# A change to a kernel

A Trainium2 kernel in raw Bass. Each change is traced through the code before it is run; then its result is given, and at the end why.

## The inputs

From the reference program:

~~~python
kernel_name = 'mk_perceiver_d1_seqx_r2_171e0f'
~~~

The reference program's inputs, by name, type and shape:

~~~text
x: float32 [16, 64, 512]
ctx_1024: float32 [16, 1601, 512]
L0_xattn_Wq: float32 [512, 512]
L0_xattn_Wk: float32 [512, 512]
L0_xattn_Wv: float32 [512, 512]
L0_xattn_Wp: float32 [512, 512]
L0_xattn_bp: float32 [512]
L0_attn_Wq: float32 [512, 512]
L0_attn_bq: float32 [512]
L0_attn_Wk: float32 [512, 512]
L0_attn_bk: float32 [512]
L0_attn_Wv: float32 [512, 512]
L0_attn_bv: float32 [512]
L0_attn_Wo: float32 [512, 512]
L0_attn_bo: float32 [512]
L0_ffn_W_fc: float32 [2048, 512]
L0_ffn_W_proj: float32 [512, 2048]
~~~

## The kernel

This version passes the check below. Parts that the changes do not touch are left out, as marked.

~~~python
import numpy as np
import concourse.bass as bass
from concourse import mybir
from contextlib import ExitStack
F32 = mybir.dt.float32
F32R = mybir.dt.float32r
ALU = mybir.AluOpType
ACT = mybir.ActivationFunctionType
AX = mybir.AxisListType
B, N, M, D = 16, 64, 1601, 512
H, DH = 16, 32
FF = 2048
P = 128
DC = D // P
MP = M + M % 2
TOK = B * N
TT = TOK // P
JT = -(-M // P)
# ... lines 19 to 23 left out
NBLK = H * DH // P
HB = P // DH
HQ = HB * N
# ... lines 27 to 48 left out
    at = place(unit) - RING
# ... lines 50 to 52 left out
def three_passes(pe, out, left, right):
    for c in range(DC):
        for n, (a, b) in enumerate(((0, 0), (1, 0), (0, 1))):
            mm = pe.matmul(out, left(a, c), right(b, c),
# ... lines 57 to 68 left out
        self.rows = raw[:, 0:DC * TOK]
        self.w_raw = raw[:, DC * TOK:DC * TOK + DC * D].rearrange("p (c e) -> p c e", c=DC)
        self.att = parts[:, :, 0:DC * TOK].rearrange("p s (c t) -> p s c t", c=DC)
        self.w_out = parts[:, :, DC * TOK:DC * TOK + DC * D].rearrange("p s (c e) -> p s c e", c=DC)
    def quarter(self, q):
        at, w = kchunk(q)
        return self.raw[:, DC * at:DC * (at + w)].rearrange("p (c m) -> p c m", c=DC)
    def part(self, s, q):
        at, w = kchunk(q)
        return self.parts[:, s, :, at:at + w]
class Shared:
    def __init__(self, nc, ctx, context):
        sb = lambda n, s, d=F32: ctx.enter_context(nc.sbuf_tensor(n, s, d))
        sem = lambda n: ctx.enter_context(nc.semaphore(n))
# ... lines 83 to 87 left out
def prologue(nc, x, yT, wq, wk, wv, q_dram, sh, ident, ones):
    ctx = ExitStack()
    with ctx:
        sb = lambda n, s, d=F32: ctx.enter_context(nc.sbuf_tensor(n, s, d))
        sem = lambda n: ctx.enter_context(nc.semaphore(n))
        HALF = TT // 2
# ... lines 94 to 104 left out
        ps = [ctx.enter_context(nc.psum_tensor(f"p_ps{i}", [P, 512], F32)) for i in range(4)]
# ... lines 106 to 108 left out
        xt_ps, xt_ok, q_ps, q_ok, q_out = sem("p_xt_ps"), sem("p_xt_ok"), sem("p_q_ps"), sem("p_q_ok"), sem("p_q_out")
        w_hi = sem("p_w_hi")
        block = ctx.enter_context(nc.Block())
        @block.sync
        def _(sp):
            for half in range(2):
                at = slice(half * HALF * P, (half + 1) * HALF * P)
                sp.dma_start(x_rows[:, half * HALF:(half + 1) * HALF],
                             x[at].rearrange("(t p) d -> p t d", p=P)).then_inc(x_in[half], 16)
            sp.dma_start(wq_sb[:], wq.rearrange("(c p) e -> p c e", p=P)).then_inc(wq_in, 16)
            for q in range(KC):
                at, w = kchunk(q)
                sp.dma_start(y.raw[:, DC * at:DC * (at + w)], yT[0, :, DC * at:DC * (at + w)]).then_inc(sh.y_in[q], 16)
            for n, w in enumerate((wk, wv)):
                sp.dma_start(wraw[:, n], w.rearrange("(c p) e -> p c e", p=P)).then_inc(w_in[n], 16)
            for i in range(NBLK):
                sp.wait_ge(q_ok, 2 * i + 2)
                sp.dma_start(q_dram[:, i, :], qs[:, i]).then_inc(q_out, 16)
            sp.wait_ge(q_out, 16 * NBLK)
# ... lines 128 to 136 left out
        def _(dve):
            for t in range(TT):
                if t % HALF == 0:
                    dve.wait_ge(x_in[t // HALF], 16)
# ... lines 141 to 150 left out
            dve.tensor_tensor(ve[:, 3, :], ve[:, 2, :], ve[:, 2, :], ALU.mult).then_inc(ln_step, 1)
            dve.wait_ge(ln_step, step + 3)
            dve.tensor_tensor(ve[:, 4, :], ve[:, 3, :], ve[:, 0, :], ALU.mult).then_inc(ln_step, 1)
            dve.wait_ge(ln_step, step + 4)
            dve.tensor_scalar(ve[:, 3, :], ve[:, 4, :], -0.5, 1.5, ALU.mult, ALU.add).then_inc(ln_step, 1)
            dve.wait_ge(ln_step, step + 5)
            dve.tensor_tensor(ve[:, 4, :], ve[:, 2, :], ve[:, 3, :], ALU.mult).then_inc(ln_step, 1)
            dve.wait_ge(ln_step, step + 6)
            for t in range(TT):
                dve.tensor_scalar(x_rows[:, t, :], x_rows[:, t, :], mv[:, t, 0:1], ve[:, 4, t:t + 1],
                                  ALU.subtract, ALU.mult).then_inc(xn_ok, 1)
            for q in range(KC):
                dve.wait_ge(sh.y_hi_ok, q + 1)
                dve.tensor_tensor(y.part(1, q), y.quarter(q), y.part(0, q).bitcast(F32),
                                  ALU.subtract).then_inc(sh.y_lo_ok, 1)
# ... lines 166 to 169 left out
        def _(act):
            act.wait_ge(ln_step, 2 * TT + 1)
            act.activation(ve[:, 1, :], ve[:, 0, :], ACT.Sqrt).then_inc(root_ok, 1)
            for t in range(TT):
                act.wait_ge(xt_ps, t + 1)
                act.activation(xnT[:, :, t * P:(t + 1) * P],
                               ps[t % 4][:].rearrange("p (c q) -> p c q", c=DC), ACT.Copy).then_inc(xt_ok, 1)
            def weights(n):
                act.wait_ge(w_in[n], 16)
                act.activation((sh.wk_s, sh.wv_s)[n][:, 0], wraw[:, n], ACT.Copy).then_inc(w_hi, 1)
            def high(q):
                act.wait_ge(sh.y_in[q], 16)
                act.activation(y.part(0, q), y.quarter(q), ACT.Copy).then_inc(sh.y_hi_ok, 1)
            for n in range(NQ):
                i, half = n // 2, n % 2
                act.wait_ge(q_ps, n + 1)
                act.activation(qs[:, i, half * 512:half * 512 + 512], ps[n % 4][:], ACT.Copy).then_inc(q_ok, 1)
# ... lines 187 to 191 left out
        def _(pe):
            pe.wait_ge(ident_ok, 2)
            for t in range(TT):
# ... lines 195 to 197 left out
                for c in range(DC):
                    mm = pe.transpose(ps[t % 4][:, c * P:(c + 1) * P], x_rows[:, t, c * P:(c + 1) * P], ident[:])
                mm.then_inc(xt_ps, 1)
            pe.wait_ge(wq_in, 16)
            pe.wait_ge(xt_ok, TT)
            for n in range(NQ):
                i, half = n // 2, n % 2
                if n >= 4:
                    pe.wait_ge(q_ok, n - 3)
                for c in range(DC):
                    mm = pe.matmul(ps[n % 4][:], wq_sb[:, c, i * P:(i + 1) * P],
                                   xnT[:, c, half * 512:half * 512 + 512], start=(c == 0), stop=(c == DC - 1))
                mm.then_inc(q_ps, 1)
def cross_attention(nc, yT, q_dram, o_dram, wp, sh, ident, ones):
    ctx = ExitStack()
    with ctx:
        sb = lambda n, s, d=F32: ctx.enter_context(nc.sbuf_tensor(n, s, d))
        sem = lambda n: ctx.enter_context(nc.semaphore(n))
        y, k_sb = sh.context, sh.k_sb
        y_in, y_hi_ok, y_lo_ok = sh.y_in, sh.y_hi_ok, sh.y_lo_ok
        v_sb = sb("v_sb", [P, JT, D])
        q_sb = sb("q_sb", [P, NBLK, N])
        prob = sb("prob", [P, NBLK, JT, HQ])
# ... lines 221 to 226 left out
        s_ps = ctx.enter_context(nc.psum_tensor("s_ps", [P, HB, 512], F32))
        small_ps = ctx.enter_context(nc.psum_tensor("small_ps", [P, 512], F32))
        turned, spread = small_ps[:, 0:HQ], small_ps[:, HQ:2 * HQ]
        o_ps, total_ps = small_ps[:, 0:N], small_ps[:, N:2 * N]
        full, act_out, dve_out = sem("ring_full"), sem("ring_act_out"), sem("ring_dve_out")
        q_in, s_full, s_out = sem("q_in"), sem("s_full"), sem("s_out")
        tree, turn_ok, peak_ok, diag_ok = sem("tree"), sem("turn_ok"), sem("peak_ok"), sem("diag_ok")
        spread_ok, row_ok, sub_ok, exp_ok = sem("spread_ok"), sem("row_ok"), sem("sub_ok"), sem("exp_ok")
        sum_step, pv_ok, rec_ok, o_out, o_stored = (sem("sum_step"), sem("pv_ok"), sem("rec_ok"), sem("o_out"),
                                                    sem("o_stored"))
        wp_in, o_back, out_hi = sem("wp_in"), sem("o_back"), sem("out_hi")
# ... lines 238 to 250 left out
        def _(sp):
# ... lines 252 to 256 left out
            def load_q(batch):
                sp.dma_start(q_sb[:], q_dram[:, :, bass.ds(batch * N, N)]).then_inc(q_in, 16)
            def store(batch):
                sp.wait_ge(o_out, NBLK * (batch + 1))
                sp.dma_start(o_dram[:, :, bass.ds(batch * N, N)], o_sb[:]).then_inc(o_stored, 16)
            load_q(0)
            with sp.Fori(0, B - 1) as b:
                for q in range(KC):
                    sp.wait_ge(y_lo_ok, KC * b + q + 1)
                    load(b + 1, q)
                sp.wait_ge(s_full, 2 * NBLK * (b + 1))
                load_q(b + 1)
                store(b)
            sp.wait_ge(y_lo_ok, KC * B)
            sp.dma_start(y.w_raw, wp.rearrange("(c p) e -> p c e", p=P)).then_inc(wp_in, 16)
            sp.wait_ge(o_stored, 16 * (B - 1))
            sp.dma_start(o_raw[:, :, 0:STORED], o_dram).then_inc(o_back, 16)
        @block.gpsimd
        def _(pool):
            def totals(b, i):
# ... lines 277 to 279 left out
                pool.wait_ge(exp_ok, done + 1)
                pool.tensor_tensor(acc, prob[:, i, 0, :], prob[:, i, 1, :], ALU.add).then_inc(sum_step, 1)
                for t in range(2, JT):
                    if t in (PIECES[1][0], PIECES[2][0]):
                        pool.wait_ge(exp_ok, done + 2 + (t == PIECES[2][0]))
                    pool.wait_ge(sum_step, at + t - 1)
                    m = jtile(t)
                    pool.tensor_tensor(acc[0:m], acc[0:m], prob[0:m, i, t, :], ALU.add).then_inc(sum_step, 1)
# ... lines 288 to 291 left out
        def _(act):
            def key(b, i, c):
# ... lines 294 to 298 left out
                act.activation(k_sb[:, i % 2, at:at + w], bank(unit)[:, 0:w], ACT.Copy).then_inc(act_out, 1)
            def value(b, t):
# ... lines 301 to 303 left out
                act.activation(v_sb[:, t, :], bank(KEYS + t)[:], ACT.Copy).then_inc(act_out, 1)
            def score(b, i, h):
# ... lines 306 to 309 left out
                act.activation(prob[:, i, a:z, :].rearrange("p t (g q) -> p t g q", g=HB),
                               s_ps[:, :, 0:(z - a) * N].rearrange("p g (t q) -> p t g q", q=N),
                               ACT.Copy).then_inc(s_out, 1)
            def peak_row(b, i):
                act.wait_ge(spread_ok, NBLK * b + i + 1)
                act.activation(diag[:].rearrange("p k q -> p (k q)"), spread, ACT.Copy).then_inc(row_ok, 1)
            def exponential(b, i, n):
                act.wait_ge(sub_ok, len(PIECES) * (NBLK * b + i) + n + 1)
                act.activation(piece(i, n), piece(i, n), ACT.Exp, scale=SCALE).then_inc(exp_ok, 1)
            def high(b, q):
                act.wait_ge(y_in[q], 16 * (b + 1))
                act.wait_ge(full, UNITS * (b - 1) + KEYS + LAST_V[q] + 1)
                act.activation(y.part(0, q), y.quarter(q), ACT.Copy).then_inc(y_hi_ok, 1)
# ... lines 323 to 373 left out
            act.activation(y.w_out[:, 0], y.w_raw, ACT.Copy).then_inc(out_hi, 1)
            act.wait_ge(o_back, 16)
            for c in range(DC):
                act.activation(y.att[:, 0, c, 0:STORED], o_raw[:, c, 0:STORED], ACT.Copy).then_inc(out_hi, 1)
            act.wait_ge(o_out, NBLK * B)
            act.activation(y.att[:, 0, :, STORED:TOK], o_sb[:], ACT.Copy).then_inc(out_hi, 1)
        @block.vector
        def _(dve):
            def value(b, t):
# ... lines 383 to 386 left out
                dve.tensor_copy(v_sb[0:m, t, :], bank(KEYS + t)[0:m, :]).then_inc(dve_out, 1)
            def wide(i):
                return fold[:, i::NBLK - i, :]
            def largest(b, i, h):
                at = TREE_N * (NBLK * b + i)
                if h == 0:
                    reached(dve, pv_ok, NBLK * b + i + 1 - NBLK)
                    dve.wait_ge(s_out, 2 * NBLK * b + 2 * i + 1)
                    dve.tensor_tensor(wide(i), prob[:, i, 0:2, :], prob[:, i, 2:4, :], ALU.max).then_inc(tree, 1)
                    dve.wait_ge(tree, at + 1)
                    dve.tensor_tensor(wide(i), wide(i), prob[:, i, 4:6, :], ALU.max).then_inc(tree, 1)
                    return
                dve.wait_ge(s_out, 2 * NBLK * b + 2 * i + 2)
                for n, t in enumerate((6, 8, 10)):
                    dve.wait_ge(tree, at + 2 + n)
                    dve.tensor_tensor(wide(i), wide(i), prob[:, i, t:t + 2, :], ALU.max).then_inc(tree, 1)
# ... lines 403 to 407 left out
            def peaks(b, i):
# ... lines 409 to 413 left out
                dve.tensor_tensor(diag[:], ident[:].unsqueeze(1).broadcast_to((P, 2, P)),
                                  peak[:].unsqueeze(2).broadcast_to((P, 2, P)), ALU.mult).then_inc(diag_ok, 1)
            def subtract(b, i):
                dve.wait_ge(row_ok, NBLK * b + i + 1)
                for n in range(len(PIECES)):
                    dve.tensor_tensor(piece(i, n), piece(i, n), row(n), ALU.subtract).then_inc(sub_ok, 1)
            def output(b, i):
                block = NBLK * b + i
                dve.wait_ge(pv_ok, block + 1)
                dve.reciprocal(rec[:], total_ps).then_inc(rec_ok, 1)
                dve.wait_ge(rec_ok, block + 1)
                if i == 0:
                    reached(dve, o_stored, 16 * b)
                dve.tensor_tensor(o_sb[:, i, :], o_ps, rec[:], ALU.mult).then_inc(o_out, 1)
            def low(b, q):
                dve.wait_ge(y_hi_ok, KC * b + q + 1)
                dve.tensor_tensor(y.part(1, q), y.quarter(q), y.part(0, q).bitcast(F32),
                                  ALU.subtract).then_inc(y_lo_ok, 1)
# ... lines 432 to 488 left out
        def _(pe):
# ... lines 490 to 512 left out
            def scores(b, i, h):
                a, z = half_tiles(h)
                if h == 0:
                    pe.wait_ge(act_out, ACT_N * b + KC * (i + 1))
                    if i == 0:
                        pe.wait_ge(q_in, 16 * (b + 1))
                reached(pe, s_out, 2 * NBLK * b + 2 * i + h)
                for t in range(a, z):
                    for g in range(HB):
                        rows = slice(g * DH, (g + 1) * DH)
                        for side in range(2):
                            at = t * P + side * N
                            mm = pe.matmul(s_ps[side * N:(side + 1) * N, g, (t - a) * N:(t - a + 1) * N],
                                           k_sb[rows, i % 2, at:at + N], q_sb[rows, i, :], start=True, stop=True)
                mm.then_inc(s_full, 1)
            def turn(b, i):
                pe.wait_ge(tree, TREE_N * (NBLK * b + i + 1))
                for k in range(2):
                    mm = pe.transpose(turned[:, k * P:(k + 1) * P], fold[:, i, k * P:(k + 1) * P], ident[:])
                mm.then_inc(turn_ok, 1)
# ... lines 533 to 540 left out
            def weigh(b, i):
# ... lines 542 to 545 left out
                pe.wait_ge(exp_ok, len(PIECES) * (block + 1))
# ... lines 547 to 552 left out
                for g in range(HB):
                    mm = pe.matmul(total_ps[g * DH:(g + 1) * DH, :], ones[:, 0:DH], fold[:, i, g * N:(g + 1) * N],
                                   start=True, stop=True)
                mm.then_inc(pv_ok, 1)
            def batch(b, past):
# ... lines 558 to 565 left out
                scores(b, 0, 0)
                keys(b, 1, 1)
                scores(b, 0, 1)
# ... lines 569 to 573 left out
                for i in (2, 3):
# ... lines 575 to 579 left out
                    turn(b, i - 2)
                    scores(b, i - 1, 0)
                    keys(b, i, 1)
                    spread_peaks(b, i - 2)
                    scores(b, i - 1, 1)
# ... lines 585 to 594 left out
                scores(b, 3, 0)
                turn(b, 2)
                values(b, 1)
                spread_peaks(b, 2)
                scores(b, 3, 1)
# ... lines 600 to 602 left out
                turn(b, 3)
# ... lines 604 to 616 left out
class OutputAndNorm:
    HALF = TT // 2
    def __init__(self, nc, ctx, tag, att, w, x, xnT, rows, ident, bank):
        sb = lambda n, s, d=F32: ctx.enter_context(nc.sbuf_tensor(f"{tag}_{n}", s, d))
        sem = lambda n: ctx.enter_context(nc.semaphore(f"{tag}_{n}"))
        self.att, self.w, self.x, self.xnT, self.ident = att, w, x, xnT, ident
        self.product, self.turn = bank[:4], bank[4:]
        self.xn = rows.rearrange("p (t d) -> p t d", t=TT)
        self.stats, self.mv, self.ve = sb("stats", [P, TT, 6]), sb("mv", [P, TT, 2]), sb("ve", [P, 5, TT])
        self.biased, self.added, self.step, self.var_ok, self.root_ok = (
            sem("biased"), sem("added"), sem("step"), sem("var"), sem("root"))
        self.xn_ok, self.full, self.turned, self.hi_ok, self.lo_ok = (
            sem("xn_ok"), sem("full"), sem("turned"), sem("hi_ok"), sem("lo_ok"))
        self.n = 0
    def pe_products(self, pe, tiles):
        for t in tiles:
            if t >= 4:
                pe.wait_ge(self.added, t - 3)
            three_passes(pe, self.product[t % 4][:], lambda a, c: self.att[:, a, c, t * P:(t + 1) * P],
                         lambda a, c: self.w[:, a, c, :]).then_inc(self.full, 1)
    def pe_turn(self, pe, tiles):
        for t in tiles:
# ... lines 639 to 641 left out
            for c in range(DC):
                mm = pe.transpose(self.turn[t % 4][:, c * P:(c + 1) * P], self.xn[:, t, c * P:(c + 1) * P],
                                  self.ident[:])
            mm.then_inc(self.turned, 1)
    def act_root(self, act, half):
        at = slice(half * self.HALF, (half + 1) * self.HALF)
        act.wait_ge(self.var_ok, half + 1)
        act.activation(self.ve[:, 1, at], self.ve[:, 0, at], ACT.Sqrt).then_inc(self.root_ok, 1)
    def act_high(self, act, tiles):
        for t in tiles:
            act.wait_ge(self.turned, t + 1)
            act.activation(self.xnT[:, 0, :, t * P:(t + 1) * P],
                           self.turn[t % 4][:].rearrange("p (c q) -> p c q", c=DC), ACT.Copy).then_inc(self.hi_ok, 1)
    def dve_low(self, dve, tiles):
        for t in tiles:
            dve.wait_ge(self.hi_ok, t + 1)
            dve.tensor_tensor(self.xnT[:, 1, :, t * P:(t + 1) * P],
                              self.turn[t % 4][:].rearrange("p (c q) -> p c q", c=DC),
                              self.xnT[:, 0, :, t * P:(t + 1) * P].bitcast(F32), ALU.subtract).then_inc(self.lo_ok, 1)
    def dve_add(self, dve, tiles):
        x = self.x
        for t in tiles:
            dve.wait_ge(self.biased, t + 1)
            dve.wait_ge(self.full, t + 1)
            dve.tensor_tensor(x[:, t, :], self.product[t % 4][:], x[:, t, :], ALU.add).then_inc(self.added, 1)
# ... lines 667 to 669 left out
    def dve_norm(self, dve, half):
        mv, ve, step = self.mv, self.ve, self.step
        tiles = range(half * self.HALF, (half + 1) * self.HALF)
        at = slice(half * self.HALF, (half + 1) * self.HALF)
# ... lines 674 to 679 left out
        dve.wait_ge(self.root_ok, half + 1)
        dve.reciprocal(ve[:, 2, at], ve[:, 1, at]).then_inc(step, 1)
        self.n += 1
        for out, a, b in ((3, 2, 2), (4, 3, 0)):
            dve.wait_ge(step, self.n)
            dve.tensor_tensor(ve[:, out, at], ve[:, a, at], ve[:, b, at], ALU.mult).then_inc(step, 1)
            self.n += 1
        dve.wait_ge(step, self.n)
        dve.tensor_scalar(ve[:, 3, at], ve[:, 4, at], -0.5, 1.5, ALU.mult, ALU.add).then_inc(step, 1)
        self.n += 1
        dve.wait_ge(step, self.n)
        dve.tensor_tensor(ve[:, 4, at], ve[:, 2, at], ve[:, 3, at], ALU.mult).then_inc(step, 1)
        self.n += 1
        dve.wait_ge(step, self.n)
        for t in tiles:
            dve.tensor_scalar(self.xn[:, t, :], self.x[:, t, :], mv[:, t, 0:1], ve[:, 4, t:t + 1],
                              ALU.subtract, ALU.mult).then_inc(self.xn_ok, 1)
def output_and_qkv(nc, x, bp, attn_w, attn_b, context, x_sb, xnT, qT, kT, v_sb, ident):
    ctx = ExitStack()
    with ctx:
        sb = lambda n, s, d=F32: ctx.enter_context(nc.sbuf_tensor(n, s, d))
        sem = lambda n: ctx.enter_context(nc.semaphore(n))
        bp_sb, bv_sb, b_col = sb("bp_sb", [P, D]), sb("bv_sb", [P, D]), sb("b_col", [P, 2, NBLK])
        wq_s = sb("awq_s", [P, 2, DC, D], F32R)
        w_qk = sb("aw_raw", [P, 2, DC, D])
        w_raw = [w_qk[:, 0], w_qk[:, 1], context.w_raw]
        att_room = [context.att[:, a].rearrange("p c t -> p (c t)").rearrange("p (s c e) -> p s c e", s=2, c=DC)
                    for a in range(2)]
        w_s = [wq_s[:], *att_room]
        bank = [ctx.enter_context(nc.psum_tensor(f"co_ps{i}", [P, 512], F32)) for i in range(8)]
        norm = OutputAndNorm(nc, ctx, "co", context.att, context.w_out, x_sb, xnT, context.rows, ident, bank)
        x_in, bp_in, b_in, bv_in = [sem(f"x_in{n}") for n in range(4)], sem("bp_in"), sem("b_in"), sem("bv_in")
        w_in = [sem(f"aw_in{n}") for n in range(3)]
        w_hi, w_lo, full, qk_out, v_out = sem("aw_hi"), sem("aw_lo"), sem("qkv_full"), sem("qk_out"), sem("v_out")
        block = ctx.enter_context(nc.Block())
        HALF = OutputAndNorm.HALF
# ... lines 716 to 718 left out
        def _(sp):
            sp.dma_start(bp_sb[:], bp.rearrange("(a d) -> a d", a=1).broadcast_to((P, D))).then_inc(bp_in, 16)
            for n in range(4):
                sp.dma_start(x_sb[:, 2 * n:2 * n + 2], x[2 * n * P:(2 * n + 2) * P].rearrange(
                    "(t p) d -> p t d", p=P)).then_inc(x_in[n], 16)
            for n, w in enumerate(attn_w):
                sp.dma_start(w_raw[n], w.rearrange("(c p) e -> p c e", p=P)).then_inc(w_in[n], 16)
            for n, b in enumerate(attn_b[:2]):
                sp.dma_start(b_col[:, n, :], b).then_inc(b_in, 16)
            sp.dma_start(bv_sb[:], attn_b[2].rearrange("(a d) -> a d", a=1).broadcast_to((P, D))).then_inc(bv_in, 16)
        @block.gpsimd
        def _(pool):
            pool.wait_ge(bp_in, 16)
            for t in range(TT):
                if t % 2 == 0:
                    pool.wait_ge(x_in[t // 2], 16)
                pool.tensor_tensor(x_sb[:, t, :], x_sb[:, t, :], bp_sb[:], ALU.add).then_inc(norm.biased, 1)
        @block.scalar
        def _(act):
            def weights(n):
                act.wait_ge(w_in[n], 16)
                act.activation(w_s[n][:, 0], w_raw[n], ACT.Copy).then_inc(w_hi, 1)
            def units(which):
                for u in which:
                    half, n, i = u // 8, u // 4 % 2, u % 4
                    act.wait_ge(full, u + 1)
                    act.activation((qT, kT)[n][:, i, half * 512:(half + 1) * 512], bank[u % 4][:], ACT.Identity,
                                   bias=b_col[:, n, i:i + 1]).then_inc(qk_out, 1)
            norm.act_root(act, 0)
            weights(0)
            norm.act_high(act, range(HALF))
            norm.act_root(act, 1)
            act.wait_ge(norm.full, TT)
            weights(1)
            act.wait_ge(b_in, 32)
            units(range(EARLY))
            norm.act_high(act, range(HALF, TT))
            weights(2)
            units(range(EARLY, QK))
        @block.vector
        def _(dve):
            def weights(n):
                dve.wait_ge(w_hi, n + 1)
                dve.tensor_tensor(w_s[n][:, 1], w_raw[n], w_s[n][:, 0].bitcast(F32), ALU.subtract).then_inc(w_lo, 1)
            norm.dve_add(dve, range(HALF))
            norm.dve_norm(dve, 0)
            norm.dve_add(dve, range(HALF, HALF + 1))
            weights(0)
            norm.dve_add(dve, range(HALF + 1, TT - 2))
            norm.dve_low(dve, range(HALF))
            norm.dve_add(dve, range(TT - 2, TT))
            norm.dve_norm(dve, 1)
            weights(1)
            norm.dve_low(dve, range(HALF, TT))
            weights(2)
            dve.wait_ge(bv_in, 16)
            for t in range(TT):
                dve.wait_ge(full, QK + t + 1)
                dve.tensor_tensor(v_sb[:, t, :], bank[t % 4][:], bv_sb[:], ALU.add).then_inc(v_out, 1)
        @block.tensor
        def _(pe):
            def units(which):
                for u in which:
                    half, n, i = u // 8, u // 4 % 2, u % 4
                    pe.wait_ge(w_lo, n + 1)
                    pe.wait_ge(norm.lo_ok, HALF * (half + 1))
                    if u < 4:
                        pe.wait_ge(norm.added, HALF + u + 1)
                    else:
                        pe.wait_ge(qk_out, u - 3)
                    three_passes(pe, bank[u % 4][:], lambda a, c: w_s[n][:, a, c, i * P:(i + 1) * P],
                                 lambda a, c: xnT[:, a, c, half * 512:(half + 1) * 512]).then_inc(full, 1)
            norm.pe_products(pe, range(TT - 2))
            norm.pe_turn(pe, range(HALF))
            norm.pe_products(pe, range(TT - 2, TT))
            units(range(EARLY))
            norm.pe_turn(pe, range(HALF, TT))
            units(range(EARLY, QK))
            pe.wait_ge(w_lo, 3)
            for t in range(TT):
                if t < 4:
                    pe.wait_ge(qk_out, QK - 3 + t)
                else:
                    pe.wait_ge(v_out, t - 3)
                three_passes(pe, bank[t % 4][:], lambda a, c: xnT[:, a, c, t * P:(t + 1) * P],
                             lambda a, c: w_s[2][:, a, c, :]).then_inc(full, 1)
def self_attention(nc, qT, kT, v_sb, alibi, wo, context, ident):
    ctx = ExitStack()
    with ctx:
# ... lines 808 to 969 stand in the diff
    STEPS, BETA = 5, 0.9
    GROUPS = [range(0, 4), range(4, 6), range(6, 8)]
    LAST_TILES = GROUPS[-1]
    BANKS = [(0, 1, 2, 3), (0, 1), (2, 3)]
    ALL = len(GROUPS) * FB
    OPS = 3 * (STEPS - 1) + 2
    PER_BLOCK = 3
    RAW, WS, AS, HS, HB = 4, 5, 2, 4, 4
    HALF = OutputAndNorm.HALF
    AHEAD = 2
    EARLY = 1
    ctx = ExitStack()
    with ctx:
        sb = lambda n, s, d=F32: ctx.enter_context(nc.sbuf_tensor(n, s, d))
        sem = lambda n: ctx.enter_context(nc.semaphore(n))
        w_raw = sb("f_raw", [P, RAW, 2 * D])
        w_s = sb("f_w", [P, WS, 2, 2 * D], F32R)
        relu = sb("f_relu", [P, AS, 512])
        sq = sb("f_sq", [P, AS, 512])
        h_s = sb("f_h", [P, HS, 2, 512], F32R)
        bo_sb = sb("bo_sb", [P, D])
        bank = [ctx.enter_context(nc.psum_tensor(f"f_ps{i}", [P, 512], F32)) for i in range(8)]
        h_ps, y_ps = bank[:4], bank[4:]
        norm = OutputAndNorm(nc, ctx, "so", context.att, context.w_out, x_sb, xnT, context.rows, ident, bank)
        y_sb = context.rows.rearrange("p (t d) -> p t d", t=TT)
        acc = context.w_raw
        w_in = [sem(f"f_w_in{n}") for n in range(RAW)]
        state = w_raw[:].rearrange("p r (h d) -> p (r h) d", d=D)
        bo_in = sem("bo_in")
        w_hi, w_lo, h_full, relu_ok, sq_ok, h_hi, h_lo = (sem("f_w_hi"), sem("f_w_lo"), sem("f_h_full"), sem("f_relu"),
                                                          sem("f_sq"), sem("f_h_hi"), sem("f_h_lo"))
        y_part, y_out, spike, done, stored = (sem("f_y_part"), sem("f_y_out"), sem("f_spike"), sem("f_done"),
                                              sem("f_stored"))
        block = ctx.enter_context(nc.Block())
        def tokens(n):
            tiles = GROUPS[n // FB]
            return slice(tiles[0] * P, (tiles[-1] + 1) * P), len(tiles) * P
        @block.sync
        def _(sp):
            sp.dma_start(bo_sb[:], bo.rearrange("(a d) -> a d", a=1).broadcast_to((P, D))).then_inc(bo_in, 16)
            for n in range(ALL):
                if n >= RAW:
                    sp.wait_ge(w_lo, n - RAW + 1)
                sp.dma_start(w_raw[:, n % RAW, :], w_ffn[n % FB]).then_inc(w_in[n % RAW], 16)
            for t in range(TT):
                sp.wait_ge(done, t + 1)
                sp.dma_start(out[t * P:(t + 1) * P, :], x_sb[:, t, :]).then_inc(stored, 16)
            sp.wait_ge(stored, 16 * TT)
        @block.gpsimd
        def _(pool):
            pool.wait_ge(bo_in, 16)
            for t in range(TT):
                pool.tensor_tensor(x_sb[:, t, :], x_sb[:, t, :], bo_sb[:], ALU.add).then_inc(norm.biased, 1)
            for n in range(ALL):
                pool.wait_ge(w_hi, n + 1)
                pool.tensor_tensor(w_s[:, n % WS, 1, :], w_raw[:, n % RAW, :], w_s[:, n % WS, 0, :].bitcast(F32),
                                   ALU.subtract).then_inc(w_lo, 1)
        @block.scalar
        def _(act):
            def weights(n):
                act.wait_ge(w_in[n % RAW], 16 * (n // RAW + 1))
                if n >= WS:
                    act.wait_ge(y_part, n - WS + 1)
                act.activation(w_s[:, n % WS, 0, :], w_raw[:, n % RAW, :], ACT.Copy).then_inc(w_hi, 1)
            norm.act_root(act, 0)
            for n in range(WS - 2):
                weights(n)
            norm.act_high(act, range(HALF))
            norm.act_root(act, 1)
            def high(n):
                w = tokens(n)[1]
                act.wait_ge(sq_ok, n + 1)
                if n >= HS:
                    act.wait_ge(y_part, n - HS + 1)
                act.activation(h_s[:, n % HS, 0, 0:w], sq[:, n % AS, 0:w], ACT.Copy).then_inc(h_hi, 1)
            for n in range(ALL + 1):
                if n == EARLY:
                    norm.act_high(act, range(HALF, TT))
                if n < ALL:
                    w = tokens(n)[1]
# ... lines 1050 to 1053 left out
                if n >= 1:
                    high(n - 1)
                if n % FB == AHEAD - 1 and n >= FB or n == ALL:
                    group = n // FB - 1
                    act.wait_ge(y_part, (group + 1) * FB)
                    for t, k in zip(GROUPS[group], BANKS[group]):
                        act.activation(y_sb[:, t, :], y_ps[k][:], ACT.Copy).then_inc(y_out, 1)
# ... lines 1061 to 1063 left out
        def _(dve):
            def neuron(t, k, acc):
# ... lines 1066 to 1070 left out
                if k == OPS - 1:
                    return dve.scalar_tensor_tensor(x_sb[:, t, :], total, 1.0 / STEPS, x_sb[:, t, :],
                                                    ALU.mult, ALU.add)
                if k % 3 == 1:
                    return dve.scalar_tensor_tensor(charge, old, BETA, y, ALU.mult, ALU.add)
                if k % 3 == 2:
                    return dve.scalar_tensor_tensor(new, old, 1.0, charge, ALU.is_gt, ALU.subtract, reverse1=True)
                return dve.scalar_tensor_tensor(total, new, 1.0, total, ALU.is_gt, ALU.add)
# ... lines 1079 to 1088 left out
            norm.dve_add(dve, range(HALF))
            norm.dve_norm(dve, 0)
            norm.dve_add(dve, range(HALF, TT - 2))
            norm.dve_low(dve, range(HALF))
            norm.dve_add(dve, range(TT - 2, TT))
            norm.dve_norm(dve, 1)
            def square(n):
# ... lines 1096 to 1099 left out
                dve.scalar_tensor_tensor(sq[:, n % AS, 0:w], h_ps[n % HB][:, 0:w], 0.0, relu[:, n % AS, 0:w],
                                         ALU.max, ALU.mult).then_inc(sq_ok, 1)
            def low(n):
                w = tokens(n)[1]
                dve.wait_ge(h_hi, n + 1)
                dve.tensor_tensor(h_s[:, n % HS, 1, 0:w], sq[:, n % AS, 0:w], h_s[:, n % HS, 0, 0:w].bitcast(F32),
                                  ALU.subtract).then_inc(h_lo, 1)
            q = 0
            for n in range(ALL + 1):
# ... lines 1109 to 1111 left out
                if n == EARLY:
                    norm.dve_low(dve, range(HALF, TT))
# ... lines 1114 to 1118 left out
                if n >= 1:
                    low(n - 1)
# ... lines 1121 to 1138 left out
        def _(pe):
            def hidden(n):
# ... lines 1141 to 1146 left out
                if n == 0 or n == FB:
                    pe.wait_ge(norm.lo_ok, TT if n else HALF)
# ... lines 1149 to 1151 left out
            def project(n):
# ... lines 1153 to 1158 left out
                for k, bank in enumerate(BANKS[group]):
                    for m, (a, b) in enumerate(((0, 0), (1, 0), (0, 1))):
                        mm = pe.matmul(y_ps[bank][:], h_s[:, n % HS, a, k * P:(k + 1) * P],
                                       w_s[:, n % WS, b, D:2 * D],
                                       start=(f == 0 and m == 0), stop=(f == FB - 1 and m == 2))
                mm.then_inc(y_part, 1)
            norm.pe_products(pe, range(TT - 2))
            norm.pe_turn(pe, range(HALF))
            norm.pe_products(pe, range(TT - 2, TT))
            for n in range(ALL + AHEAD):
                if n < ALL:
                    hidden(n)
                if n == EARLY:
                    norm.pe_turn(pe, range(HALF, TT))
                if n >= AHEAD:
                    project(n - AHEAD)
def perceiver(nc, x, yT, xwq, xwk, xwv, xwp, xbp, awq, abq, awk, abk, awv, abv, awo, abo, w_ffn, alibi,
              out, q_dram, o_dram):
    ctx = ExitStack()
    with ctx:
        sb = lambda n, s, d=F32: ctx.enter_context(nc.sbuf_tensor(n, s, d))
# ... lines 1180 to 1185 left out
        x_sb = sb("x_sb", [P, TT, D])
        xnT = sb("xnT", [P, 2, DC, TOK], F32R)
        with nc.sbuf_tensor("qT", [P, NBLK, TOK], F32) as qT, nc.sbuf_tensor("kT", [P, NBLK, TOK], F32) as kT:
            v_sb = context.rows.rearrange("p (t d) -> p t d", t=TT)
            output_and_qkv(nc, x, xbp, (awq, awk, awv), (abq, abk, abv), context, x_sb, xnT, qT, kT, v_sb, ident)
            self_attention(nc, qT, kT, v_sb, alibi, awo, context, ident)
        output_and_feed_forward(nc, abo, w_ffn, context, x_sb, xnT, ident, out)
def kernel(x, ctx_1024, L0_xattn_Wq, L0_xattn_Wk, L0_xattn_Wv, L0_xattn_Wp, L0_xattn_bp, L0_attn_Wq, L0_attn_bq,
# ... lines 1194 to 1196 left out
    y = np.zeros((B, D, MP), np.float32)
# ... lines 1198 to 1200 left out
    fc = np.asarray(L0_ffn_W_fc).reshape(FF // P, P, DC, P).transpose(0, 3, 2, 1).reshape(FF // P, P, D)
    proj = np.asarray(L0_ffn_W_proj).T.reshape(FF // P, P, D)
    slopes = np.power(np.float32(2.0), np.linspace(-4.0, -0.3, H, dtype=np.float32))
    bias = -(slopes[:, None] * np.arange(N, dtype=np.float32)[None, :])
    bias = bias.reshape(4, 4, N).transpose(1, 0, 2).reshape(1, H * N)
    def turn(w):
        return np.ascontiguousarray(np.asarray(w).T)
# ... lines 1208 to 1227 left out
~~~

## The check

Each version is built for the chip and then run in the instruction-level simulator with its race detector on. The run must end, and the outputs must be finite and agree with the reference within bounds. A version can fail by a data race, a semaphore race, a deadlock, NaN or inf, wrong values, a read of memory that it has not written, or a refusal by the build. The simulator fills memory that was never written with NaN and refuses most reads of bytes that still belong to an earlier tile. The race detector takes semaphore waits and drains, with what follows from them, as order. Queue order serves between TensorE's matmuls and transposes, except in the row-tile case below; on another engine it does not order a compute instruction's write after an earlier compute instruction's read, whatever the distance. It also counts as data races, when nothing orders them, two engines on one PSUM bank and 32-partition quadrant, reads included; two matmuls from different row tiles of one tiling mode into one bank and quadrant; and two Pool instructions in which different Q7 cores both read or both write the same 16 partitions, the cores being counted from each operand's start partition. A wait on an engine's compute instruction covers its earlier compute instructions. Most reads of SBUF or PSUM bytes last written under another tensor's name are refused, padding included.

## Change 1, to the kernel above

~~~diff
--- before.py
+++ after.py
@@ -808,162 +808,156 @@
         sb = lambda n, s, d=F32: ctx.enter_context(nc.sbuf_tensor(n, s, d))
         sem = lambda n: ctx.enter_context(nc.semaphore(n))
         wo_raw, att, wo_s = context.w_raw, context.att, context.w_out
+        CHAIN = 3
         al_sb = sb("al_sb", [P, 4, 4 * N])
-        sc, ex, pr, pT = (sb(f"sa_{n}", [P, 2, H, N]) for n in ("scores", "exp", "prob", "prob_t"))
-        small = sb("sa_small", [P, 2, 3, H])
-        s_ps = ctx.enter_context(nc.psum_tensor("sa_s", [P, 4, 512], F32))
+        v_sw = sb("v_sw", [P, TT, D])
+        sc = sb("sa_chain", [P, CHAIN, H, N])
+        pT = sb("sa_prob_t", [P, 2, H // 2, 2, N])
+        small = sb("sa_small", [P, CHAIN, 3, H])
+        s_ps = ctx.enter_context(nc.psum_tensor("sa_s", [P, 4, 2, 4 * N], F32))
         t_ps = [ctx.enter_context(nc.psum_tensor(f"sa_t{i}", [P, 4, 2, N], F32)) for i in range(2)]
-        o_ps = ctx.enter_context(nc.psum_tensor("sa_o", [P, 2, 512], F32))
+        o_ps = ctx.enter_context(nc.psum_tensor("sa_o", [P, 2, 2, 2, 2, N], F32))
         al_in, wo_in, wo_hi, wo_lo = sem("al_in"), sem("wo_in"), sem("wo_hi"), sem("wo_lo")
+        sw_in = [sem("sa_sw_in0"), sem("sa_sw_in1")]
         s_full, s_out, max_ok, sub_ok, exp_ok = sem("sa_s_full"), sem("sa_s_out"), sem("sa_max"), sem("sa_sub"), sem("sa_exp")
         sum_ok, rec_ok, pr_ok = sem("sa_sum"), sem("sa_rec"), sem("sa_pr")
-        turned, pT_act, pT_dve, pv_ok, o_hi, o_lo = (sem("sa_turned"), sem("sa_pT_act"), sem("sa_pT_dve"),
-                                                     sem("sa_pv"), sem("sa_o_hi"), sem("sa_o_lo"))
+        turned, pT_ok, pv_ok, o_hi, o_lo = (sem("sa_turned"), sem("sa_pT"), sem("sa_pv"), sem("sa_o_hi"), sem("sa_o_lo"))
         block = ctx.enter_context(nc.Block())
+        HALF = TT // 2
         @block.sync
         def _(sp):
             sp.dma_start(al_sb[:].rearrange("p g k -> p (g k)"), alibi.broadcast_to((P, H * N))).then_inc(al_in, 16)
+            for half in range(2):
+                at = slice(half * HALF, (half + 1) * HALF)
+                sp.dma_start(v_sw[0:N, at, :], v_sb[N:P, at, :]).then_inc(sw_in[half], 16)
+                sp.dma_start(v_sw[N:P, at, :], v_sb[0:N, at, :]).then_inc(sw_in[half], 16)
             sp.dma_start(wo_raw, wo.rearrange("(c p) e -> p c e", p=P)).then_inc(wo_in, 16)
         @block.gpsimd
         def _(pool):
+            def subtract(t):
+                k = t % CHAIN
+                pool.wait_ge(max_ok, t + 1)
+                pool.tensor_tensor(sc[:, k], sc[:, k], small[:, k, 0, :].unsqueeze(2).broadcast_to((P, H, N)),
+                                   ALU.subtract).then_inc(sub_ok, 1)
+            def divide(t):
+                k = t % CHAIN
+                pool.wait_ge(rec_ok, t + 1)
+                pool.tensor_tensor(sc[:, k], sc[:, k], small[:, k, 2, :].unsqueeze(2).broadcast_to((P, H, N)),
+                                   ALU.mult).then_inc(pr_ok, 1)
             for t in range(TT + 1):
+                if t < TT:
+                    subtract(t)
                 if t >= 1:
-                    k = (t - 1) % 2
-                    pool.wait_ge(rec_ok, t)
-                    if t >= 3:
-                        pool.wait_ge(turned, 2 * (t - 2))
-                    pool.tensor_tensor(pr[:, k], ex[:, k],
-                                       small[:, k, 2, :].unsqueeze(2).broadcast_to((P, H, N)),
-                                       ALU.mult).then_inc(pr_ok, 1)
-                if t < TT:
-                    k = t % 2
-                    pool.wait_ge(max_ok, t + 1)
-                    if t >= 2:
-                        pool.wait_ge(pr_ok, t - 1)
-                    pool.tensor_tensor(ex[:, k], sc[:, k], small[:, k, 0, :].unsqueeze(2).broadcast_to((P, H, N)),
-                                       ALU.subtract).then_inc(sub_ok, 1)
-        def turned_blocks(t, n):
-            for a in range(2):
-                for b in range(2):
-                    yield (pT[b * N:(b + 1) * N, t % 2, 8 * n + a:8 * n + 8:2, :],
-                           t_ps[n][a * N:(a + 1) * N, :, b, :])
+                    divide(t - 1)
         @block.vector
         def _(dve):
-            dve.wait_ge(al_in, 16)
             def soft(t):
-                k = t % 2
+                k = t % CHAIN
                 dve.wait_ge(s_full, t + 1)
-                if t >= 2:
-                    dve.wait_ge(sub_ok, t - 1)
-                dve.scalar_tensor_tensor(sc[:, k].rearrange("p (g i) n -> p g (i n)", g=4), s_ps[:, :, 0:4 * N],
+                if t >= CHAIN:
+                    dve.wait_ge(turned, 2 * (t - CHAIN + 1))
+                dve.scalar_tensor_tensor(sc[:, k].rearrange("p (g i) n -> p g (i n)", g=4), s_ps[:, :, t % 2, :],
                                          SCALE, al_sb[:], ALU.mult, ALU.add).then_inc(s_out, 1)
                 dve.wait_ge(s_out, t + 1)
                 dve.tensor_reduce(small[:, k, 0, :], sc[:, k], AX.X, ALU.max).then_inc(max_ok, 1)
             def normal(t):
-                k = t % 2
+                k = t % CHAIN
                 dve.wait_ge(exp_ok, t + 1)
-                if t >= 2:
-                    dve.wait_ge(pr_ok, t - 1)
-                dve.tensor_reduce(small[:, k, 1, :], ex[:, k], AX.X, ALU.add).then_inc(sum_ok, 1)
+                dve.tensor_reduce(small[:, k, 1, :], sc[:, k], AX.X, ALU.add).then_inc(sum_ok, 1)
                 dve.wait_ge(sum_ok, t + 1)
                 dve.reciprocal(small[:, k, 2, :], small[:, k, 1, :]).then_inc(rec_ok, 1)
-            def turn(t):
-                for n in range(2):
-                    dve.wait_ge(turned, 2 * t + n + 1)
-                    dve.wait_ge(pT_act, 2 * t + n + 1)
-                    if t >= 2:
-                        dve.wait_ge(pv_ok, t - 1)
-                    for dst, src in list(turned_blocks(t, n))[2:]:
-                        ins = dve.tensor_copy(dst, src)
-                    ins.then_inc(pT_dve, 1)
             def low(t):
                 dve.wait_ge(o_hi, t + 1)
-                dst = att[:, :, :, t * P:(t + 1) * P].rearrange("p s i (b q) -> p s b i q", b=2)
-                src = o_ps[:, :, 0:4 * N].rearrange("p b (i q) -> p b i q", i=4)
-                for b in range(2):
-                    ins = dve.tensor_tensor(dst[:, 1, b], src[:, b], dst[:, 0, b].bitcast(F32), ALU.subtract)
+                for a in range(2):
+                    dst = att[:, :, a::2, t * P:(t + 1) * P].rearrange("p s i (b q) -> p s b i q", b=2)
+                    ins = dve.tensor_tensor(dst[:, 1], o_ps[:, a, t % 2], dst[:, 0].bitcast(F32), ALU.subtract)
                 ins.then_inc(o_lo, 1)
-            for t in range(TT + 2):
-                if t >= 2:
-                    turn(t - 2)
+            dve.wait_ge(al_in, 16)
+            for t in range(TT + 3):
+                if t < TT:
+                    soft(t)
                 if 1 <= t <= TT:
                     normal(t - 1)
-                if t < TT:
-                    soft(t)
-                if t == TT // 2 + 1:
+                if t == TT:
                     dve.wait_ge(wo_hi, 1)
                     dve.tensor_tensor(wo_s[:, 1], wo_raw, wo_s[:, 0].bitcast(F32), ALU.subtract).then_inc(wo_lo, 1)
-                if t >= 2:
-                    low(t - 2)
+                if t >= 3:
+                    low(t - 3)
             dve.wait_ge(wo_lo, 1)
         @block.scalar
         def _(act):
-            def exponentials(t):
+            def exponential(t):
                 act.wait_ge(sub_ok, t + 1)
-                act.activation(ex[:, t % 2], ex[:, t % 2], ACT.Exp).then_inc(exp_ok, 1)
-            for t in range(TT + 2):
+                act.activation(sc[:, t % CHAIN], sc[:, t % CHAIN], ACT.Exp).then_inc(exp_ok, 1)
+            def copies(t):
                 if t >= 2:
-                    u = t - 2
-                    for n in range(2):
-                        act.wait_ge(turned, 2 * u + n + 1)
-                        if u >= 2:
-                            act.wait_ge(pv_ok, u - 1)
-                        for dst, src in list(turned_blocks(u, n))[:2]:
-                            ins = act.activation(dst, src, ACT.Copy)
-                        ins.then_inc(pT_act, 1)
-                if t < TT:
-                    exponentials(t)
-                if t == TT // 2:
+                    act.wait_ge(pv_ok, t - 1)
+                for n in range(2):
+                    act.wait_ge(turned, 2 * t + n + 1)
+                    act.activation(pT[:, t % 2, 4 * n:4 * n + 4], t_ps[n][:], ACT.Copy).then_inc(pT_ok, 1)
+            def high(t):
+                act.wait_ge(pv_ok, t + 1)
+                for a in range(2):
+                    dst = att[:, 0, a::2, t * P:(t + 1) * P].rearrange("p i (b q) -> p b i q", b=2)
+                    ins = act.activation(dst, o_ps[:, a, t % 2], ACT.Copy)
+                ins.then_inc(o_hi, 1)
+            for t in range(TT + 3):
+                if t >= 3:
+                    high(t - 3)
+                if t < 2:
+                    exponential(t)
+                if 2 <= t < TT + 2:
+                    copies(t - 2)
+                    if t < TT:
+                        exponential(t)
+                if t == TT - 1:
                     act.wait_ge(wo_in, 16)
                     act.activation(wo_s[:, 0], wo_raw, ACT.Copy).then_inc(wo_hi, 1)
-                if t >= 2:
-                    act.wait_ge(pv_ok, u + 1)
-                    dst = att[:, 0, :, u * P:(u + 1) * P].rearrange("p i (b q) -> p b i q", b=2)
-                    src = o_ps[:, :, 0:4 * N].rearrange("p b (i q) -> p b i q", i=4)
-                    for b in range(2):
-                        ins = act.activation(dst[:, b], src[:, b], ACT.Copy)
-                    ins.then_inc(o_hi, 1)
         @block.tensor
         def _(pe):
             def scores(t):
-                if t >= 1:
-                    pe.wait_ge(s_out, t)
+                if t >= 2:
+                    pe.wait_ge(s_out, t - 1)
                 for i in range(4):
                     for g in range(4):
                         rows = slice(g * DH, (g + 1) * DH)
                         for b in range(2):
                             at = slice(t * P + b * N, t * P + (b + 1) * N)
-                            mm = pe.matmul(s_ps[b * N:(b + 1) * N, g, i * N:(i + 1) * N], qT[rows, i, at],
+                            mm = pe.matmul(s_ps[b * N:(b + 1) * N, g, t % 2, i * N:(i + 1) * N], qT[rows, i, at],
                                            kT[rows, i, at], start=True, stop=True)
                 mm.then_inc(s_full, 1)
             def transposes(t):
                 pe.wait_ge(pr_ok, t + 1)
                 for n in range(2):
                     if t >= 1:
-                        pe.wait_ge(pT_dve, 2 * t + n - 1)
+                        pe.wait_ge(pT_ok, 2 * t + n - 1)
                     for j in range(4):
                         mm = pe.transpose(t_ps[n][:, j].rearrange("p b q -> p (b q)"),
-                                          pr[:, t % 2, 2 * (4 * n + j):2 * (4 * n + j + 1)].rearrange(
+                                          sc[:, t % CHAIN, 2 * (4 * n + j):2 * (4 * n + j + 1)].rearrange(
                                               "p h n -> p (h n)"), ident[:])
                     mm.then_inc(turned, 1)
             def weigh(t):
-                pe.wait_ge(pT_dve, 2 * t + 2)
-                if t >= 1:
-                    pe.wait_ge(o_lo, t)
-                for b in range(2):
-                    rows = slice(b * N, (b + 1) * N)
-                    for i in range(4):
-                        for g in range(4):
-                            mm = pe.matmul(o_ps[g * DH:(g + 1) * DH, b, i * N:(i + 1) * N],
-                                           v_sb[rows, t, (4 * i + g) * DH:(4 * i + g + 1) * DH],
-                                           pT[rows, t % 2, 4 * g + i, :], start=True, stop=True)
+                pe.wait_ge(pT_ok, 2 * t + 2)
+                if t >= 2:
+                    pe.wait_ge(o_lo, t - 1)
+                for pair in range(2):
+                    for b in range(2):
+                        for a in range(2):
+                            rows, i = slice(a * N, (a + 1) * N), 2 * pair + a
+                            for g in range(4):
+                                v = v_sb if a == b else v_sw
+                                mm = pe.matmul(o_ps[g * DH:(g + 1) * DH, a, t % 2, b, pair, :],
+                                               v[rows, t, (4 * i + g) * DH:(4 * i + g + 1) * DH],
+                                               pT[rows, t % 2, 2 * g + pair, b, :], start=True, stop=True)
                 mm.then_inc(pv_ok, 1)
+            scores(0)
             for t in range(TT + 2):
+                if t + 1 < TT:
+                    scores(t + 1)
                 if t >= 2:
+                    if (t - 2) % HALF == 0:
+                        pe.wait_ge(sw_in[(t - 2) // HALF], 32)
                     transposes(t - 2)
-                if t < TT:
-                    scores(t)
-                if t >= 2:
                     weigh(t - 2)
 def output_and_feed_forward(nc, bo, w_ffn, context, x_sb, xnT, ident, out):
     FB = FF // P
~~~

### Trace

1. The diff, hunk by hunk.
- Allocation: `v_sw` [P,TT,D], a three-slot `sc`, `pT` [P,2,8,2,N], and `small` with three slots; `ex` and `pr` go.
- PSUM: `s_ps` becomes [P,4,2,4N] and `o_ps` becomes [P,2,2,2,2,N].
- Semaphores: `sw_in` is added, and `pT_ok` replaces `pT_act` and `pT_dve`.
- Sync: four DMAs copy swapped halves of `v_sb` into `v_sw`.
- Pool: subtract and divide work in place on `sc`.
- Vector: `soft`, `normal` and `low` get new waits and slots; `turn` goes.
- Scalar: the exponential is in place; `copies` takes all turned data; `high` comes one trip later.
- Tensor: scores run one tile ahead with two halves; `weigh` uses `o_ps` halves by t%2.

2. Space. PSUM: `s_ps` is 4·2·256·4 = 8192 B, four banks. Each `t_ps` is 4·2·64·4 = 2048 B, one bank, and there are two. `o_ps` is 2·2·2·2·64·4 = 4096 B, two banks. The sum is eight banks, which fits.
SBUF: the old four buffers and `small` took 32768 + 384 B. The new ones take 16384 + 12288 + 8192 + 576 = 37440 B, a growth of 4288 B. With `al_sb` this stage takes 41536 B beside the 32768 B of `qT` and `kT`, 74304 B in all. The feed-forward stage takes at least 16384 + 40960 + 4096 + 4096 + 16384 + 2048 = 83968 B without them and fits, so this does too.

3. `v_sw` contents. `v_sw[0:N]` comes from `v_sb[N:P]` and the reverse, with both DMAs of a half incrementing `sw_in[half]`. PE waits for 32 at t-2 = 0 and 4, which is the full count of both. Each tile in `at` is covered before `weigh` reads it. `v_sb` was written in the earlier block, as before.

4. Head mapping. Transpose j of bank n takes heads 2(4n+j) and 2(4n+j)+1, so partition half a is head parity and the free index b is the batch. `pT[rows, t % 2, 2 * g + pair, b, :]` then means head 2(2g+pair)+a = 4g+i with i = 2·pair+a. That matches the `(g i)` order of `sc`. V rows for batch b at partitions of half a come from `v_sb` if a == b, else `v_sw`. The destination `att[..., a::2, ...]` gets pair as i index, and (b q) as columns. The values agree.

5. Slot reuse of `sc`. Does `soft(3)` overwrite slot 0 too early? It waits `turned` >= 2·(3-3+1) = 2, which is `transposes(0)` complete. That follows `pr_ok` 1, so subtract, exponential, sum and divide of tile 0 are complete too. At t = 7 it waits for 10, tile 4's transposes, and slot 7%3 = 1 = 4%3. The three `small` columns follow the same chain.

6. Deadlock at the first full trip. PE at t=2 does `scores(3)` (waits `s_out` >= 2), then `transposes(0)` (waits `pr_ok` 1). Pool order is subtract 0, subtract 1, divide 0. Subtract 1 needs `max_ok` 2 from `soft(1)`, which DVE issues before `normal(0)`; then `rec_ok` 1 follows. ACT at t=2 does `copies(0)` and then exponential 2. DVE's `soft(3)` needs only `transposes(0)`, and `low(0)` at t=3 needs `o_hi` 1, which ACT gives first at t=3. At the end DVE's trip 8 waits `wo_hi`, posted in ACT's trip 7. No cycle appears.

7. `pT` and `t_ps`. `copies(t)` waits `pv_ok` >= t-1, so `weigh(t-2)` has released the slot. `transposes(t)` for bank n waits `pT_ok` >= 2t+n-1, which is exactly the copy of bank n of tile t-1. For t=1: 1 and 2. Each `t_ps` bank is therefore handed between PE and ACT one at a time.

8. Scores bank. Which bank does each half of `s_ps` lie in? For each g the extent is 2·256·4 = 2048 B, so both halves, t%2 = 0 and 1, sit in one bank g. PE's run: `scores(0)` signals `s_full` 1; then t=0 gives `scores(1)`, where `if t >= 2` is false, so no wait stands before it. DVE's `soft(0)` waits `s_full` >= 1 and reads `s_ps[:, :, 0, :]` over all 128 partitions of banks 0 to 3. `scores(1)` writes `s_ps[b*N:(b+1)*N, g, 1, ...]` in the same banks and the same quadrants. The bytes differ, but the Trainium skill's PSUM page says that a TensorE write and a VectorE access in one bank and quadrant collide even at disjoint columns, and asks for guarding by bank × quadrant.

9. Could another wait order them? PE has no wait between `scores(0)` and `scores(1)`, and DVE waits only for the first of them and for `al_in`. `s_full` 2 is not awaited by `soft(0)`. So neither direction is ordered. A middle trip: PE's `scores(4)` at t=3 waits `s_out` >= 3, which is `soft(2)`, while `soft(3)` waits `s_full` >= 4 and reads half 1. `scores(4)` writes half 0 of the same banks, again unordered. The removed wait `pe.wait_ge(s_out, t)` was the one that kept them apart.

10. Output bank. `o_ps` for fixed a is 2·2·2·64·4 = 2048 B, one bank per a with both t%2 halves. Row tile a writes only bank a, so row tiles do not meet. But `weigh(1)` has no `o_lo` wait, and at later t it waits `o_lo` >= t-1, tile t-2. `high(0)` on ACT needs only `pv_ok` 1 and reads bank a while `weigh(1)` writes it. `low(0)` stands likewise. `weigh(1)` waits `pT_ok` 4, posted at ACT's trip 3 after `high(0)` in program order; a wait on an engine's compute instruction covers its earlier compute instructions, so `high(0)` is in fact ordered before `weigh(1)`. `low(0)` on DVE only follows `o_hi` 1 and is not ordered against `weigh(1)`, so a second conflict remains.

11. Weighing. Space, mapping, slot reuse and progress hold. The faults are two engines on one PSUM bank and quadrant, among them `scores(t+1)` against `soft(t)`, met from `scores(1)` on, and later `weigh(t+1)` against `low(t)`. The first has no ordering wait on either side, so the race detector should report it. The forecast is a data race.

Verdict before the run: it fails with a data race (chance of passing: 3 in 100).

### Result

The version failed with a data race.

~~~text
PsumBankConflict: PSUM bank conflict (core 0): DVE READ(sa_s) and the earlier PE WRITE(sa_s) both use PSUM bank 0, partitions 0-31, and nothing orders them: the earlier instruction is PE instruction #16537 and engine DVE is only synchronized with PE instructions through #16512.
Prior Instruction I-5993 :  PE Matmult out=[dt.float32@sa_s_set+448:[[2048, 64], [1, 64]]] in=[dt.float32@kT_set+3200:[[4096, 32], [1, 64]], dt.float32@qT_set+3200:[[4096, 32], [1, 64]]] start_tensor_calc=True stop_tensor_calc=True tile_size=(32, 64) tile_position=(0, 0) 
Current Instruction I-5758 : DVE TensorScalarPtr wait:S[sa_s_full]>=1 out=[dt.float32@sa_chain_set:[[3072, 128], [1, 1024]]] in=[dt.float32@sa_s_set:[[2048, 128], [512, 4], [1, 256]], 0.1767766952966369, dt.float32@al_sb_set:[[1024, 128], [1, 1024]]] op0=AluOpType.mult reverse0=False op1=AluOpType.add reverse1=False apply_transpose=False is_tensor_scalar_addr=False is_scalar_tensor_tensor=True is_tensor_tensor_scan=False negate_second_output=False  update:S[sa_s_out]++1
~~~

## Trying a fix

Steps 8 and 9 found this: the matmul at sa_s_set+448, kT_set+3200 is `scores(1)`, PE #16537; `soft(0)` waits `sa_s_full`>=1, ordering it only through #16512. Eight full banks leave no second score set, so waits must separate the engines; step 10's `o_ps` needs the same.

~~~diff
--- before.py
+++ after.py
@@ -917,6 +917,6 @@
         def _(pe):
             def scores(t):
-                if t >= 2:
-                    pe.wait_ge(s_out, t - 1)
+                if t >= 1:
+                    pe.wait_ge(s_out, t)
                 for i in range(4):
                     for g in range(4):
@@ -939,6 +939,6 @@
             def weigh(t):
                 pe.wait_ge(pT_ok, 2 * t + 2)
-                if t >= 2:
-                    pe.wait_ge(o_lo, t - 1)
+                if t >= 1:
+                    pe.wait_ge(o_lo, t)
                 for pair in range(2):
                     for b in range(2):
~~~

`scores(t)` now follows `soft(t-1)`, and `weigh(t)` follows `low(t-1)`, which itself waited for `high(t-1)`, so each bank has one engine at a time. The new risk is a cycle: at PE trip t the waits need `soft(t)` and `low(t-3)`, both in DVE trip t and fed by PE trip t-1. DVE's `wo_hi` wait needs only ACT trip 7. None appears; left-out allocations are a small remaining risk. Chance of passing: 90 in 100.

The patched version passed the check.

The run confirms that the two restored waits cure the conflicts in the simulator: it passed, though not on a chip. It tested them together, so neither is proven alone. Given up are `scores(t+1)` beside `soft(t)` and `weigh(t+1)` beside `low(t)`. The `t % 2` halves of `s_ps` and `o_ps` stay but buy neither overlap; the in-place chain and the early `scores(t+1)` remain.

## Why change 1 failed

The deciding rule is in the check's text and on the PSUM page of the Trainium skill: order by bank and quadrant, even where the columns differ. Before the change, `pe.wait_ge(s_out, t)` under `if t >= 1` protected these lines. A chip would be harmed if the accesses overlap in time: the page reports `PSUM_COLLISION`, with wrong data for most colliding readers. This kernel was not run on a chip.

The trace in hindsight. Steps 8 and 9 decided it, naming the exact pair and the removed wait.

Step 1 is false in saying that `soft`, `normal` and `low` all get new waits: only `soft` does, while `normal` loses its `pr_ok` wait and `low` keeps its `o_hi` wait. The verdict does not rest on this.

Step 6 is false in "DVE's `soft(3)` needs only `transposes(0)`": it also waits `s_full` >= 4, from `scores(3)`, which PE issues before `transposes(0)`, so the deadlock verdict stands. Step 10 first says `high(0)` "reads bank a while `weigh(1)` writes it"; that is false, since `pT_ok` 4 comes after `high(0)`, as the step itself then corrects.

Its second fault, `low(0)` against `weigh(1)`, holds by the code but was not reported. The patched version lacks it, through `pe.wait_ge(o_lo, t)` under `if t >= 1`. The pass of that version, with the same `v_sw`, `sc` and `pT` code, settles the space, head mapping and progress doubts for the simulator.

To carry over. When a PSUM tile is double-buffered and its release wait is loosened, compute which 2 KiB bank and which 32-partition quadrants each half lies in. Where two halves share a bank and a quadrant, accesses to them by two different engines must be ordered, whichever comes first.
